# A change to a kernel

A Trainium2 kernel in raw Bass. Each change is traced through the code before it is run; then its result is given, and at the end why.

## The inputs

From the reference program:

~~~python
kernel_name = 'mk_decoder_postln_d1_seqx_r4_d24b9d'
~~~

The reference program's inputs, by name, type and shape:

~~~text
x: float32 [4, 1024, 256]
ctx_768: float32 [4, 77, 192]
L0_attn_g: float32 [256]
L0_attn_w_qkv: float32 [3072, 256]
L0_attn_w_out: float32 [256, 1024]
L0_attn_pm: float32 [2, 16, 16, 64]
L0_xattn_Wq: float32 [256, 256]
L0_xattn_bq: float32 [256]
L0_xattn_Wk: float32 [192, 256]
L0_xattn_bk: float32 [256]
L0_xattn_Wv: float32 [192, 256]
L0_xattn_bv: float32 [256]
L0_xattn_Wo: float32 [256, 256]
L0_xattn_bo: float32 [256]
L0_ffn_gate_w: float32 [8, 256]
L0_ffn_w_gate: float32 [8, 256, 352]
L0_ffn_w_up: float32 [8, 256, 352]
L0_ffn_w_down: float32 [8, 352, 256]
L0_ffn_sw_gate: float32 [256, 352]
L0_ffn_sw_up: float32 [256, 352]
L0_ffn_sw_down: float32 [352, 256]
L0_ffn_shared_gate_w: float32 [1, 256]
~~~

## The kernel

This version passes the check below. Parts that the changes do not touch are left out, as marked.

~~~python
from contextlib import ExitStack
import concourse.bass as bass
from concourse import mybir
F32 = mybir.dt.float32
BF16 = mybir.dt.bfloat16
F16 = mybir.dt.float16
I32 = mybir.dt.int32
ALU = mybir.AluOpType
ACT = mybir.ActivationFunctionType
AX = mybir.AxisListType
P = 128
D = 256
KD = D // P
H, DH = 16, 64
SEG, MEM = 128, 16
NK = SEG + MEM
HX, DX = 16, 16
NCTX, CCTX = 77, 192
E, I = 9, 352
NE = 8
IT = [(0, 128), (128, 128), (256, 96)]
ROPE_HALF = DH // 2
SCALE = DH ** -0.5
XSCALE = DX ** -0.5
CLAMP = 10000.0
RMS_EPS = 1.1920929e-07
LN_EPS = 1e-5
TT = 512
NB = TT // P
FLAT = (HX // 2) * NCTX
NCH = -(-FLAT // P)
OG = (HX // 2) * (DX + 1)
IP = 384
BB = 8
NQ = 2 * BB + NE - 1
CONTEXT = "ck . cv . cb .".split()
# ... lines 37 to 43 stand in the diff
    pieces = []
    for j in range(2):
        pieces += [[("up", j, 0)], [("up", j, 1), ("hi", j, 0)], [("up", j, 2), ("hi", j, 1)], [("hi", j, 2)],
                   [("down", j, 0)], [("down", j, 1)]]
    return pieces
def routed_steps():
    pieces = [[("load", 0), ("load", 1)], [("load", 2), ("turn", 0)]]
    for q in range(NQ + 2):
        if q < NQ:
            pieces += [([("turn", q + 1)] if q + 1 < NQ else []) + [("both", q)]]
# ... lines 54 to 60 stand in the diff
            pieces += [[("fs", t // NB)], [("fr", t // NB)], [("fn", t // NB)]]
    return pieces
M_USE, M_N = {}, 0
_shared = shared_steps()
_order = [step for mark in LAST_ROUTER for step in ([("rank",)] if mark == "kp" else _shared.pop(0) if mark == "+" else [])]
for _step in _order + sum(routed_steps(), []):
    if _step[0] in ("up", "down", "rank", "turn", "both", "flip", "back"):
        M_USE[_step] = M_N
        M_N += 2 if _step[0] in ("up", "both") else 1
CHUNKS = [0, 2, 1, 3, 4, 5]
MAGIC = float(0x5F3759DF)
PASSES = [(0, 0), (0, 1), (1, 0)]
W_SCALE, X_SCALE, H_SCALE = 64.0, 64.0, 32.0
class Ring:
    def __init__(self, sem, name, slots):
        self.slots = slots
        self.filled = [sem(f"{name}_filled{s}") for s in range(slots)]
        self.drained = [sem(f"{name}_drained{s}") for s in range(slots)]
    def full(self, base, k):
        return self.filled[k % self.slots], base + (k // self.slots + 1)
    def free(self, base, k):
        return self.drained[k % self.slots], base + (k // self.slots + 1)
    def done(self, base, k):
        return self.drained[k % self.slots], base + (k // self.slots + 2)
    def credit(self, eng):
        for s in self.drained:
            eng.sem_inc(s, 1)
class Chain:
    def __init__(self, sem, eng):
        self.sem, self.eng, self.at, self.base = sem, eng, 0, 0
    def start(self, base):
        self.base, self.at = base, 0
    def then(self, ins):
        self.at += 1
        ins.then_inc(self.sem, 1)
        self.eng.wait_ge(self.sem, self.base + self.at)
RSQRT_STEPS = 12
def rsqrt_steps(dve, chain, out, var, eps, tmp_a, tmp_b):
    chain.then(dve.tensor_scalar(tmp_a, var, eps, None, ALU.add))
    chain.then(dve.tensor_scalar(tmp_b.bitcast(I32), tmp_a.bitcast(I32), 1, None, ALU.logical_shift_right))
    chain.then(dve.tensor_scalar(out.bitcast(I32), tmp_b.bitcast(I32), -1.0, MAGIC, ALU.mult, ALU.add))
    for _ in range(3):
        chain.then(dve.tensor_tensor(tmp_b, out, out, ALU.mult))
        chain.then(dve.scalar_tensor_tensor(out=tmp_b, in0=tmp_b, scalar=-0.5, in1=tmp_a, op0=ALU.mult, op1=ALU.mult))
        chain.then(dve.scalar_tensor_tensor(out=out, in0=tmp_b, scalar=1.5, in1=out, op0=ALU.add, op1=ALU.mult))
def bcast(ap, axis, n):
    shape = list(ap.shape)
    return ap.unsqueeze(axis).broadcast_to(shape[:axis] + [n] + shape[axis:])
ORDER = [("x", 0), ("x", 1), ("s", 0), ("s", 1), ("p", 0), ("s", 2), ("s", 3), ("p", 1), ("t", 0), ("s", 4), ("t", 1), ("m", 0),
         ("s", 5), ("p", 2), ("a", 0), ("a", 1), ("r", 0), ("s", 6), ("t", 2), ("s", 7), ("p", 3), ("t", 3), ("m", 1),
         ("a", 2), ("r", 1), ("o", 0), ("p", 4), ("a", 3), ("r", 2), ("r", 3), ("y", 0), ("o", 1), ("p", 5), ("y", 1)]
PROJECT, ATTEND = "xpr", "stmaoy"
QKV_X, QKV_W, OUT_X, OUT_W = 16.0, 64.0, 16.0, 64.0
def steps(kinds):
    return [s for s in ORDER if s[0] in kinds]
def uses(kinds, of):
    return {s: n for n, s in enumerate(s for s in steps(kinds) if s[0] in of)}
def self_attention(nc, dram, keep, y_dram):
    x_d, rope_d = dram["x"], dram["rope"]
    segs = x_d.shape[0] // SEG
    ident = keep["ident"]
    with ExitStack() as ctx:
        def sb(name, shape, dt=F32):
            return ctx.enter_context(nc.sbuf_tensor(name, shape, dt))
        def sem(name):
            return ctx.enter_context(nc.semaphore(name))
        wqkv32 = sb("w_qkv", [P, KD, 3 * H * DH])
        wo32 = sb("w_out", [P, H * DH // P, D])
        wqkv = sb("w_qkv_split", [P, 2, KD, 3 * H * DH], F16)
        wo = sb("w_out_split", [P, 2, H * DH // P, D], F16)
        gs = sb("rms_gain_scaled", [P, KD])
        g = sb("rms_gain", [P, KD])
        identb = sb("identity_bf16", [P, P], BF16)
        cmask = sb("causal_mask", [P, 2, NK], BF16)
        STAT = 4
        xs = sb("x_for_stats", [P, 2, segs // STAT, D])
        ms = sb("mean_square", [P, segs])
        rstd = sb("rms_reciprocal", [P, segs])
        tmp_a = sb("rms_tmp_a", [P, segs])
        tmp_b = sb("rms_tmp_b", [P, segs])
# ... lines 141 to 193 left out
        T_PER, Q_PER, S_PER, O_PER = (len(uses(PROJECT + ATTEND, of)) // 2 for of in ("xrtmo", "py", "s", "a"))
        T_FIRST, Q_FIRST = len(uses(PROJECT, "xr")) // 2, len(uses(PROJECT, "p")) // 2
        class Segment:
            def __init__(self, s, cur, turn, nturn, kinds=PROJECT + ATTEND):
                self.s, self.n, self.cur, self.nxt, self.turn, self.nturn = s, s + 1, cur, 1 - cur, turn, nturn
                self.steps, self.first = steps(kinds), False
# ... lines 200 to 202 left out
            def before(cls):
                it = cls(0, 1, 0, 0, PROJECT)
                it.n, it.t, it.q, it.first = 0, 0, 0, True
                return it
        def each_segment(eng, program):
# ... lines 208 to 211 left out
            last = segs // 2 - 1
            program(Segment(segs - 2, 0, last, last))
            program(Segment(segs - 1, 1, last, last, ATTEND))
        block = ctx.enter_context(nc.Block())
        @block.sync
        def _(sp):
# ... lines 218 to 257 left out
            last = segs // 2 - 2
            sg = Segment(segs - 4, 0, last, last)
# ... lines 260 to 262 left out
            sg = Segment(segs - 3, 1, last, last + 1)
            store(sg)
            reload_residual(sg)
            store(Segment(segs - 2, 0, last + 1, last + 1))
            store(Segment(segs - 1, 1, last + 1, last + 1, ATTEND))
# ... lines 268 to 289 left out
        def _(pe):
            pe.wait_ge(s_static, 2)
            pe.wait_ge(s_small, 16 * 9)
            def program(sg):
                cur, nxt, n = sg.cur, sg.nxt, sg.n
                for kind, k in sg.steps:
# ... lines 296 to 301 left out
                    if kind == "p":
# ... lines 303 to 305 left out
                        if sg.first:
# ... lines 307 to 523 left out
def cross_attention_and_experts(nc, dram, keep, y_dram, out):
    batches = dram["ctx_t"].shape[0]
    tiles = dram["x"].shape[0] // TT // batches
    ident = keep["ident"]
    with ExitStack() as ctx:
# ... lines 529 to 606 left out
        ps_m = ctx.enter_context(nc.psum_tensor("ps2_m", [P, 4, 512], F32))
        T_FIRST = {"tx": 0, "a0": 2, "a1": 5, "a2": 8, "a3": 11, "to": 14, "t2": 16}
        T_N = 18
        Q_K, Q_V, Q_VB, Q_PREP = 0, 1, 2, 6
        Q_FIRST, Q_N = {}, 0
        for step in LAYER + ROUTER:
            if step in ("q", "o", "r") or step[0] in "sw":
                Q_FIRST[step] = Q_N
                Q_N += Q_COST[step[0]]
        RANK = M_USE["rank",]
        H_N = len(IT) * tiles + NQ
        rt = Ring(sem, "x_transpose", 2)
        rq = Ring(sem, "x_project", 2)
        rm = Ring(sem, "x_matrix", 4)
        T_TURNS, Q_TURNS, M_TURNS = T_N * tiles // 2, (Q_PREP + Q_N * tiles) // 2, M_N // 4
        s_w = sem("x_weights_loaded")
        s_ffn = [sem(f"expert_loaded{e}") for e in range(E)]
        s_ctx = sem("ctx_loaded")
        s_static = sem("x_static_ready")
        s_y1 = [sem("y1_loaded0"), sem("y1_loaded1")]
        s_kbd = sem("ctx_k_blocks_ready")
        s_chain = sem("attention_chain")
        s_final = sem("final_norm_chain")
        s_step = sem("stats_waited")
        s_x1 = sem("x1_ready")
        s_x1b = sem("x1_and_bias_ready")
        s_max = sem("x_max_ready")
        s_sub = sem("x_shifted")
        s_exp = sem("x_exp_ready")
        s_recip = sem("x_recip_ready")
        s_x2 = sem("x2_ready")
        s_ex = sem("router_exp_ready")
        s_fin = sem("out_ready")
        s_whi = sem("expert_hi_ready")
        s_wlo = sem("expert_lo_ready")
        s_x2lo = sem("x2_lo_ready")
        s_pace = sem("waited")
        s_epace = sem("tile_expert_waited")
        s_adopt = sem("batch_adopted")
        s_zero = sem("pairs_zeroed")
        s_scat = sem("pairs_scattered")
        s_xin = [sem(f"pairs_loaded{n}") for n in range(3)]
        s_xqhi = sem("pairs_hi_ready")
        s_val = [sem(f"values_stored{n}") for n in range(2)]
        s_gath = [sem(f"values_gathered{n}") for n in range(2)]
        s_add = sem("values_added")
        s_hhi = sem("hidden_hi_ready")
        s_hlo = sem("hidden_lo_ready")
        s_out = sem("out_stored")
        LN_STEPS = 2 * NB + RSQRT_STEPS
        ROUTER_STEPS = 20
        CHAIN = 2 * LN_STEPS + ROUTER_STEPS
        PLACE_STEPS = 1 + BB + 15
        CHAIN_B = CHAIN * tiles + PLACE_STEPS
        FINAL_B = BB + 2 * LN_STEPS
        block = ctx.enter_context(nc.Block())
        class Tile:
            def __init__(self, i, off, j):
                self.i, self.off, self.j = i, off, j
                self.blocks = self.before(NB)
                self.ip, self.it, self.tQ = self.batches(Q_TURNS), self.before(T_N // 2), Q_PREP + Q_N * j
                self.chain = self.batches(CHAIN_B) + j * CHAIN
                self.im = self.batches(M_TURNS)
            def batches(self, per):
                return self.i * per + self.off * per
            def before(self, per):
                return self.i * (per * tiles) + (self.off * tiles + self.j) * per
            def rows(self):
                return bass.ds(self.before(TT), TT)
        class Stage:
            def __init__(self, i, attend, experts, more, first=False):
                self.tiles = [Tile(i, attend, j) for j in range(tiles)] if attend is not None else []
                self.experts = Tile(i, experts, 0) if experts is not None else None
                self.more, self.first = more, first
            def following(self, a):
                if a.j + 1 < tiles:
                    return Tile(a.i, a.off, a.j + 1)
                return Tile(a.i, a.off + 1, 0) if self.more else None
            def steps(self):
                f = self.experts
# ... lines 687 to 712 stand in the diff
                program(Stage(i, 1, 0, True))
            program(Stage(batches - 2, 1, 0, False))
            program(Stage(batches - 1, None, 0, False))
        def per_slot(f, n, slots, per=16):
            each = len(range(n % slots, NQ, slots))
            return f.batches(per * each) + per * (n // slots + 1)
        small = [(wq[:, :, :], dram["xWq"].rearrange("(k p) n -> p k n", p=P)),
                 (wk[:, 0, :], dram["xWk"][0:P, :]), (wk[0:CCTX - P, 1, :], dram["xWk"][P:CCTX, :]),
                 (wv[:, 0, :], dram["xWv"][0:P, :]), (wv[0:CCTX - P, 1, :], dram["xWv"][P:CCTX, :]),
                 (wo[:, :, :], dram["xWo"].rearrange("(k p) n -> p k n", p=P)),
                 (bq[:, :], dram["xbq"]), (bk[:, :], dram["xbk"]),
                 (bv[:, :], dram["xbv"].partition_broadcast(NCTX)), (bo[:, :], dram["xbo"].partition_broadcast(P)),
                 (spread[:, :], dram["spread"]), (maskv[:, :, :], dram["maskv"]), (maskk[:, :], dram["maskk"]),
                 (rev[:, :], dram["rev"]), (lower[:, :], dram["lower"]), (qnum[:, :], dram["qnum"]), (gw[:, :, :], dram["router"].rearrange("(k p) e -> p k e", p=P))]
        def staging(e):
            flat = hS32[:, :, :].rearrange("p n t -> p (n t)") if e % 2 else acc[:, 0:6, :].rearrange("p t d -> p (t d)")
            gate, up = (flat[:, w * KD * IP:(w + 1) * KD * IP].rearrange("p (k i) -> p k i", k=KD) for w in range(2))
            return gate, up, (xin if e % 2 else fin)[:, 0:len(IT), :]
        def staged(e):
            gate, up, down = staging(e)
            return [(gate, lambda d: d["w_gate"][e].rearrange("(k p) m -> p k m", p=P)),
                    (up, lambda d: d["w_up"][e].rearrange("(k p) m -> p k m", p=P)),
                    (down[:, 0:2, :], lambda d: d["w_down"][e, 0:2 * P, :].rearrange("(n p) d -> p n d", p=P)),
                    (down[0:I - 2 * P, 2, :], lambda d: d["w_down"][e, 2 * P:I, :])]
        def splits(e):
            gate, up, down = staging(e)
            last = I - 2 * P
            return [(gate, wg[:, :, :, e, :]), (up, wu[:, :, :, e, :]), (down[:, 0:2, :], wd[:, :, e, 0:2, :]),
                    (down[0:last, 2:3, :], wd[0:last, :, e, 2:3, :])]
        @block.sync
        def _(sp):
            for ring in (rt, rq, rm):
                ring.credit(sp)
            for s in (s_x1, s_x2, s_exp, s_out, s_val[0], s_val[1]):
                sp.sem_inc(s, 1)
            sp.sem_inc(s_x2lo, KD)
            sp.sem_inc(s_hlo, SIL)
            def load(a):
                if a.j == 0:
                    ctx_t = dram["ctx_t"][bass.ds(a.batches(1), 1), :, :].rearrange("b c k -> (b c) k")
                    sp.dma_start(ctxT[:, 0, :], ctx_t[0:P, :]).then_inc(s_ctx, 16)
                    sp.dma_start(ctxT[0:CCTX - P, 1, :], ctx_t[P:CCTX, :]).then_inc(s_ctx, 16)
                sp.dma_start(y1[:, a.j, :, :], y_dram[a.rows(), :].rearrange("(t p) d -> p t d", p=P)).then_inc(s_y1[a.j], 16)
            for dst, src in small[:4]:
                sp.dma_start(dst, src).then_inc(s_w, 16)
            load(Tile(0, 0, 0))
            for dst, src in small[4:]:
                sp.dma_start(dst, src).then_inc(s_w, 16)
            sp.wait_ge(s_static, 6)
            sp.dma_start(pairs_dram.rearrange("(t p) d -> p t d", p=P), bcast(gath[:, 0, 0, :], 1, NQ)).then_inc(s_zero, 16)
            def program(stage):
                if stage.first:
                    for e in range(E):
                        if e >= 2:
                            sp.wait_ge(s_wlo, e - 1)
                        for dst, part in staged(e):
                            sp.dma_start(dst, part(dram)).then_inc(s_ffn[e], 16)
                for step, a in stage.steps():
                    if step == "n1s" and stage.following(a):
                        sp.wait_ge(s_x2, a.blocks + 1)
                        load(stage.following(a))
                    elif step[0] == "load":
                        q = step[1]
                        if q == 0:
                            sp.wait_ge(s_scat, a.batches(16 * 2 * BB) + 16 * 2 * BB)
                        if q >= 3:
                            sp.wait_ge(*rm.full(a.batches(M_TURNS), M_USE["turn", q - 3]))
                        sp.dma_start(xin[:, q % 3, :], pairs_dram[q * P:(q + 1) * P, :]).then_inc(s_xin[q % 3], 16)
                    elif step[0] == "back":
                        q = step[1]
                        sp.wait_ge(*rm.done(a.batches(M_TURNS), M_USE[step]))
                        sp.dma_start(values_dram[q * P:(q + 1) * P, :], eo[:, q % 2, :]).then_inc(s_val[q % 2], 16)
                    elif step[0] == "fn":
                        h = step[1]
                        sp.wait_ge(s_fin, a.batches(BB) + (h + 1) * NB)
                        sp.dma_start(out[bass.ds(a.batches(BB * P) + h * NB * P, NB * P), :].rearrange("(t p) d -> p t d", p=P),
                                     fin[:, :, :]).then_inc(s_out, 16)
            each_stage(sp, program)
            sp.wait_ge(s_out, 16 * tiles * batches + 1)
        @block.gpsimd
        def _(pool):
# ... lines 794 to 800 left out
            def program(stage):
                for step, a in stage.steps():
# ... lines 803 to 812 left out
                    elif step == "t2":
                        for k in range(KD):
                            pool.wait_ge(*rt.done(a.it, T_FIRST["t2"] + k))
                            pool.tensor_tensor(x2s[:, a.j, 1, k, :], x2T[:, k, :], x2s[:, a.j, 0, k, :],
                                               ALU.subtract).then_inc(s_x2lo, 1)
                    elif step[0] == "scatter":
# ... lines 819 to 826 left out
                    elif step[0] == "gather":
                        t = step[1]
                        if t == 0:
                            for n in range(2):
                                last = max(range(n, NQ, 2))
                                pool.wait_ge(s_val[n], per_slot(a, last, 2) + 1)
# ... lines 833 to 841 left out
        def _(pe):
# ... lines 843 to 845 left out
            def program(stage):
# ... lines 847 to 935 left out
                def router():
                    turned(T_FIRST["t2"])
# ... lines 938 to 944 left out
                def rank():
                    pe.wait_ge(s_chain, a.batches(CHAIN_B) + (CHAIN * tiles + 1 + BB))
# ... lines 947 to 951 left out
                def shared_up(j, n):
                    if n == 0:
                        pe.wait_ge(s_wlo, E)
                        pe.wait_ge(s_x2lo, a.batches(KD * tiles) + KD * (j + 2))
# ... lines 956 to 964 left out
                def shared_down(j, u):
                    if u == 0:
                        pe.wait_ge(s_hlo, a.batches(len(IT) * tiles) + (len(IT) * (j + 1) + SIL))
# ... lines 968 to 998 left out
                def flip(q):
# ... lines 1000 to 1002 left out
                    for n in range(len(IT)):
                        part = slice(n * P, (n + 1) * P)
                        ins = pe.transpose(ps_m[:, use % 4, part], sil[:, (len(IT) * tiles + q) % SIL, part], ident[:, :])
                    ins.then_inc(rm.filled[use % 4], 1)
                def routed_down(q):
# ... lines 1008 to 1016 left out
                    expert.pop(q)
                for step, a in stage.steps():
# ... lines 1019 to 1038 left out
                    elif step == "t2":
                        turn(x2[:, NB * a.j:NB * a.j + NB, :], T_FIRST["t2"], lambda t: (s_x2, a.blocks + (t + 2)))
                    elif step == "r":
                        router()
                    elif step == "kp":
# ... lines 1044 to 1058 left out
        def _(dve):
# ... lines 1060 to 1080 left out
            def program(stage):
# ... lines 1082 to 1168 left out
                def count_before():
                    chain.start(a.batches(CHAIN_B) + tiles * CHAIN)
# ... lines 1171 to 1216 left out
                def add_routed(t):
                    if t == 0:
                        for u in range(2):
                            for j in range(tiles):
# ... lines 1221 to 1227 left out
                for step, a in stage.steps():
# ... lines 1229 to 1261 left out
                    elif step == "r1":
                        router_shift()
                    elif step == "r2":
                        dve.wait_ge(s_ex, a.before(2) + 2)
                        first_of(chosen(0), ex[:, :, :], m1)
                    elif step == "r3":
                        router_second()
                    elif step == "r4":
                        router_weights()
                    elif step == "k0":
                        count_before()
                    elif step == "k1":
# ... lines 1274 to 1287 left out
                    elif step[0] == "both":
                        times_up(len(IT) * tiles + step[1], M_USE[step], (P, IP))
                    elif step[0] == "flip":
                        q = step[1]
                        use = M_USE[step]
                        dve.wait_ge(s_hhi, a.batches(H_N) + (len(IT) * tiles + q + 1))
# ... lines 1294 to 1305 left out
                    elif step[0] == "fn":
                        h = step[1]
                        dve.wait_ge(s_out, a.batches(16 * tiles) + (16 * h + 1))
# ... lines 1309 to 1311 left out
        def _(act):
            act.wait_ge(s_w, 16 * len(small))
            act.wait_ge(s_static, 6)
            def program(stage):
# ... lines 1316 to 1344 left out
                def silu(k, use, cols):
                    act.wait_ge(*rm.full(a.im, use))
                    if k < len(IT) * tiles + SIL:
                        act.wait_ge(s_hlo, a.batches(len(IT) * tiles) + min(max(k + 1, SIL), len(IT) * tiles + SIL))
                    else:
                        act.wait_ge(*rm.full(a.im, M_USE["flip", k - len(IT) * tiles - SIL]))
# ... lines 1351 to 1365 left out
                for step, a in stage.steps():
# ... lines 1367 to 1385 left out
                    elif step == "t2":
                        for k in range(KD):
                            use = T_FIRST["t2"] + k
# ... lines 1389 to 1392 left out
                    elif step == "re":
# ... lines 1394 to 1404 left out
                    elif step[0] == "both":
                        silu(len(IT) * tiles + step[1], M_USE[step], (P, IP))
# ... lines 1407 to 1441 left out
def laid_out(np, a):
# ... lines 1443 to 1456 left out
    rope = np.concatenate([pos.pop("rope")] * x.shape[0])
    join = lambda routed, shared: np.concatenate([routed, shared[None]])
# ... lines 1459 to 1471 left out
def kernel(**inputs):
    import numpy as np
    import concourse.bacc as bacc
    from concourse.bass_utils import run_bass_kernel_spmd
    given = {k: np.asarray(v) for k, v in inputs.items()}
    arrays = {f"in_{k}": np.ascontiguousarray(v) for k, v in laid_out(np, given).items()}
    nc = bacc.Bacc("TRN2", target_bir_lowering=False, num_devices=1)
    dram = {k[3:]: nc.dram_tensor(k, v.shape, mybir.dt.from_np(v.dtype), kind="ExternalInput").ap() for k, v in arrays.items()}
# ... lines 1480 to 1482 left out
    return r.results[0]["out"].reshape(given["x"].shape)
~~~

## The check

Each version is built for the chip and then run in the instruction-level simulator with its race detector on. The run must end, and the outputs must be finite and agree with the reference within bounds. A version can fail by a data race, a semaphore race, a deadlock, NaN or inf, wrong values, a read of memory that it has not written, or a refusal by the build. The simulator fills memory that was never written with NaN and refuses most reads of bytes that still belong to an earlier tile. The race detector takes semaphore waits and drains, with what follows from them, as order. Queue order serves between TensorE's matmuls and transposes, except in the row-tile case below; on another engine it does not order a compute instruction's write after an earlier compute instruction's read, whatever the distance. It also counts as data races, when nothing orders them, two engines on one PSUM bank and 32-partition quadrant, reads included; two matmuls from different row tiles of one tiling mode into one bank and quadrant; and two Pool instructions in which different Q7 cores both read or both write the same 16 partitions, the cores being counted from each operand's start partition. A wait on an engine's compute instruction covers its earlier compute instructions. Most reads of SBUF or PSUM bytes last written under another tensor's name are refused, padding included.

## Change 1, to the kernel above

~~~diff
--- before.py
+++ after.py
@@ -37,7 +37,7 @@
 LAYER = ("n1s . n1r . n1n . tx . q . s0 . . s1 . e0 . a0 . w0 s2 . e1 . a1 . w1 s3 . . e2 . a2 . w2 . e3 . a3 . w3 . to . o . "
          "n2s . n2r . n2n .").split()
 ROUTER = "t2 . r . r1 . re . r2 . r3 . r4 .".split()
-LAST_ROUTER = "t2 r + r1 + re + r2 + r3 + r4 + k0 + kp + k1 scatter + + + +".split()
+LAST_ROUTER = ("t2 + r + c c r1 + c c re c c r2 c + r3 + r4 c c k0 + c c kp c c k1 scatter c + + + + + +").split()
 LATER = 4
 Q_COST = {"q": 2, "s": 4, "w": 1, "o": 2, "r": 1}
 def shared_steps():
@@ -54,7 +54,9 @@
         pieces += [([("load", q + 3)] if q + 3 < NQ else []) + ([("flip", q - 1)] if 0 < q <= NQ else [])
                    + ([("back", q - 2)] if q >= 2 else [])]
     pieces[-1] += [("gather", 0), ("gather", 1)]
-    pieces += [[], []]
+    return pieces
+def combine_steps():
+    pieces = []
     for t in range(BB):
         pieces += [[("add", t)] + ([("gather", t + 2)] if t + 2 < BB else [])]
         if t % NB == NB - 1:
@@ -687,26 +689,35 @@
                 pieces = [([("cut", e)], None) for e in range(E)] if self.first else []
                 if f:
                     pieces = [([], f)] * LATER + [(piece, f) for piece in routed_steps()]
+                work = []
                 for a in self.tiles:
                     last = a.j == tiles - 1
-                    for step in (CONTEXT if a.j == 0 else []) + LAYER + ([] if last else ROUTER):
-                        if step != ".":
-                            yield step, a
-                        elif pieces:
-                            work, of = pieces.pop(0)
-                            yield from ((piece, of) for piece in work)
-                for work, of in pieces:
-                    yield from ((piece, of) for piece in work)
+                    work += [(step, a) for step in (CONTEXT if a.j == 0 else []) + LAYER + ([] if last else ROUTER)]
+                dots, dot, given = sum(step == "." for step, a in work), 0, 0
+                for step, a in work:
+                    if step != ".":
+                        yield step, a
+                        continue
+                    dot += 1
+                    while given < len(pieces) and (given < dot if self.first else given * dots < dot * len(pieces)):
+                        yield from ((piece, pieces[given][1]) for piece in pieces[given][0])
+                        given += 1
+                for piece, of in pieces[given:]:
+                    yield from ((step, of) for step in piece)
+                combine, shared = combine_steps() if f else [], shared_steps()
                 if self.tiles:
-                    shared = shared_steps()
                     for step in LAST_ROUTER:
                         if step == "scatter":
                             yield ("scatter",), self.tiles[0]
-                        elif step != "+":
+                        elif step == "+":
+                            yield from ((piece, self.tiles[0]) for piece in shared.pop(0))
+                        elif step != "c":
                             yield step, self.tiles[-1]
-                        else:
-                            yield from ((piece, self.tiles[0]) for piece in shared.pop(0))
+                        elif combine:
+                            yield from ((piece, f) for piece in combine.pop(0))
                     assert not shared, shared
+                for piece in combine:
+                    yield from ((step, f) for step in piece)
         def each_stage(eng, program):
             program(Stage(0, 0, None, True, first=True))
             with eng.Fori(0, batches - 2) as i:
~~~

### Trace

1. The diff, hunk by hunk.
- Hunk 1: `LAST_ROUTER` gets new places for "+" and adds "c" marks. It feeds `_order`, hence `M_USE` (ring `rm`, the four banks of `ps_m`).
- Hunk 2: `routed_steps` loses two empty pieces and the add/fs/fr/fn pieces, which move to `combine_steps`. It touches `acc`, the gather slots, `fin`, `s_gath`, `s_add`, `s_final`, `s_fin` and `s_out`.
- Hunk 3: `Stage.steps` spreads routed pieces over the dots in proportion. It hands combine pieces of batch f out at "c" and shared pieces of the present batch at "+".

2. Do the piece counts match the marks? `shared_steps` gives 6 pieces per j, 12 in all. The new "+" marks are: after t2 one, after r one, after r1 one, before r3 one, before r4 one, after k0 one, and six at the end. That is 12, so `assert not shared, shared` holds and `shared.pop(0)` never meets an empty list. Combine gives 8 adds and 2 x (fs, fr, fn), 14 in all. The "c" marks are 2 before r1, 2 before re, 2 before r2, 1 after it, 2 after r4, 2 before kp, 2 before k1, 1 after scatter: 14.

3. Does `M_USE` still match the run order? `_order` maps "+" to the popped piece, "kp" to rank and "c" to the empty list. Shared work uses 6 ups x 2 + 4 downs + 1 rank = 17. Routed work uses 23 turns + 46 + 23 flips + 23 backs = 115. `M_N` = 132 and `M_TURNS` = 33, a whole number. In a stage, all 54 pieces of f precede "t2" of the last tile, and then come the present batch's shared uses. Combine pieces name no use in `M_USE`. Rank moves to just after down(0,1), in both `_order` and the stream. The ring numbering stays consistent.

4. Does the spreading give every piece once? Dots: 3 context, 26 `LAYER`, 7 `ROUTER`, 26 `LAYER` = 62. Pieces: 4 + 2 + 23 + 25 = 54. At dot 1, 0*62 < 54 gives piece 0, and 62 < 54 is false, so one piece goes out. At dot 30, 26*62 = 1612 < 1620 gives piece 26, and at dot 31, 27*62 = 1674 is not below 1674, so none goes out. At dot 62, 53*62 < 62*54 holds and all 54 are out. In the first stage `given < dot` gives one cut per dot, as before, and combine is `[]`, so "c" does nothing. In the last stage `work` is empty; the tails emit the 54 pieces and then the 14.

5. Is there a cycle from up(0,0) standing before "r"? PE waits `s_x2lo` for `KD * (j + 2)`, with j = 0: 4 over the batch base, made of the credit 2 and tile 0's 2. Pool made those at tile 0's t2, far earlier. `s_wlo` reaches E in the first stage after cut 8, which precedes. Up(1,0) wants 6 and follows scatter, so it comes after the last tile's t2. Every visible wait here points backwards in the one order that all engines walk. No hang appears.

6. Is `acc` overwritten before f's adds read it? Down(0,0) is the fifth "+". Before it stand 7 "c": add 0 to 3, fs 0, fr 0, fn 0. A `ps_m` slot of 512 fp32 holds two blocks of D = 256, so down(0,0) and down(0,1) fill tile 0's four blocks, the ones add 0 to 3 used. Down(1,*) comes after scatter and the last "c", after add 7. Program order is right. Is it backed by a semaphore? hi(0,2) is issued after fn 0, and PE's `shared_down` waits `s_hlo` for all 3 hidden slices of tile 0. The evacuating engine waits on PE's fill. If hi runs on VectorE, as flip's wait on `s_hhi` suggests, the path add, final-norm chain, hi, lo, down, `acc` is ordered. The lines of hi and of the evacuation are left out.

7. Do the present batch's router results clobber what f's adds or gathers use? Tile 0's r4 ends at dot 36. In the old order add 0 was piece 4 + 50 + 2 = 56, so tile 0's weights were already rewritten before f's adds. The passing code must therefore hold the values per batch, and `s_adopt`, "batch_adopted", names such a copy. Where it sits is left out. The sharp places are r4 and k0, ahead of add 4 to 7 and add 6 to 7. Rank waits for `CHAIN * tiles + 1 + BB`, which makes k0 nine chained steps, and PE reads their counts. The 15 others can belong to k1, which stands after add 7, fs 1 and fr 1. A copy at k1 would follow all adds, and an add needs its gather landed, so the gather's index reads are over as well.

8. Do the two DVE chains disturb each other when interleaved? `Chain.start` sets base and count on one object. Router and placement count on `s_chain`, while final norms have `s_final` with `FINAL_B = BB + 2 * LN_STEPS`. They are two semaphores, so r1 to k1 between adds do not change final's counts. Each step given to `Chain.then` waits for itself. Old piece 60 (fs 0) already fell between n2r and n2n, so a norm in flight beside fs is not new. Router scratch beside fs/fr is new; its tensors are left out.

9. DRAM scratch. Is `values_dram` rewritten while f's gathers read it? The next back(0) store waits `rm.done` of back, which needs flip(0), which DVE issues after add 7 had its gathered data. Is `pairs_dram` rewritten by scatter before f's last load was read? All 23 turns, and the stores that gather 0 waits on, precede it on Pool. The gather's `s_val` wait covers the last store in each slot, which follows from the last load.

10. `fin` and output: fn h on DVE waits `s_out` for `16 * h + 1` over the base, and SP's fn waits `s_fin` for `(h + 1) * NB` and stores. fn 0 and fn 1 keep their order, and the next SP work that needs other engines is in the next stage. `s_out` ends at 16 * 2 * batches + 1, as the last wait asks.

11. Weighing. Counts, ring numbers and visible waits all close. The riskiest new access is the write of `acc` by down(0,0) beside f's adds. The printed `s_hlo` wait in `shared_down`, behind hi(0,2) after the seventh "c", closes it as far as shown. The open residue is the place of the adoption and the unseen scratch. The forecast is a pass, with a race or stale weights as the main alternative.

Verdict before the run: it passes the check (chance of passing: 73 in 100).

### Result

The version passed the check.

## Why change 1 passed

A near version deadlocked:

~~~text
DeadlockException: Deadlock detected!
simulate(): machine quiescent with 47 timeline(s) still parked — deadlock:
  core 0 I-13162: parked on SemWait { wait: SyncWait { sync_type: semaphore, id: 177, ant_name: Some("y1_loaded1"), wait_mode: sem_ge_imm, wait_value: Some(16), wait_reg: None }, receive_overhead_ns: 7 }
  core 0 I-16056: parked on SemWait { wait: SyncWait { sync_type: semaphore, id: 148, ant_name: Some("x_transpose_filled0"), wait_mode: sem_ge_imm, wait_value: Some(10), wait_reg: None }, receive_overhead_ns: 8 }
[cut]
~~~

From that version to this one:

~~~diff
--- before.py
+++ after.py
@@ -700,5 +700,5 @@
                         continue
                     dot += 1
-                    while given * dots < dot * len(pieces):
+                    while given < len(pieces) and (given < dot if self.first else given * dots < dot * len(pieces)):
                         yield from ((piece, pieces[given][1]) for piece in pieces[given][0])
                         given += 1
~~~

The weak place is the first stage, where `pieces` holds nine `("cut", e)`. SP runs `if stage.first` before it walks any step: for e = 8 it waits `sp.wait_ge(s_wlo, e - 1)`, that is 7, so cuts 0 to 6 must be done. Only afterwards does SP reach "n1s" and `load(stage.following(a))`, which fills `s_y1[1]` for tile 1.

The kept line, `given < dot if self.first`, puts cut 6 at dot 7 and cut 8 at dot 9, inside tile 0, which needs only the load already issued by `load(Tile(0, 0, 0))`.

The near version spread nine cuts over 62 dots. Cut 5 fell at dot 35, cut 6 at dot 42. Tile 0 ends at dot 36 (3 + 26 + 7), so tile 1's "n1s" came before cut 6. It needs `y1_loaded1` at 16; SP, which would load it, waits for cut 6. The message shows that wait, and `x_transpose_filled0` at 10, tile 1's first transpose (9 + 0 + 1). SP's own parked wait is not among the printed lines; it is likely the other half. The rule comes from the code: SP's blocking loads stand ahead of its step walk.

On a chip. No chip run of this version is shown, and a pass in the simulator leaves that open.

The trace in hindsight. The forecast was right. Step 4 held the deciding fact, "one cut per dot, as before", but did not say why that pace matters. Step 5 is false in "Every visible wait here points backwards in the one order that all engines walk": in the first stage SP waits `s_wlo` up to 7 before walking any step, so tile 1's load depends on cut 6. Step 11 accordingly named `acc` as the riskiest place and left this one out. Steps 6, 7 and 8 leaned on left-out lines: the hi and `acc` evacuation, the place of the adoption, the router scratch. The pass settles these for the simulator's check only. The counts of 12, 14, 54, 62 and 132 recount correctly.

To carry over. When a change re-spaces work in a shared step order, check any engine that blocks on that work before it enters the order, and confirm the work is due before the first step needing that engine's later loads.
